# A change to a kernel

A Trainium2 kernel in Tile for eight cores. Each change is traced through the code before it is run; then its result is given, and at the end why.

## The inputs

From the reference program:

~~~python
kernel_name = 'mk_adaln_d1_jaxref_r8_272dc4'
~~~

The reference program's inputs, by name, type and shape, before any split over the cores:

~~~text
L0_attn_x: bfloat16 [8, 256, 256]
L0_attn_rms1_w: bfloat16 [256]
L0_attn_rms2_w: bfloat16 [256]
L0_attn_Wq: bfloat16 [256, 1536]
L0_attn_Wk: bfloat16 [256, 1536]
L0_attn_Wv: bfloat16 [256, 3072]
L0_attn_Wa: bfloat16 [256, 32]
L0_attn_Wb: bfloat16 [256, 32]
L0_attn_Wg: bfloat16 [256, 3072]
L0_attn_dt_bias: bfloat16 [32]
L0_attn_A_log: bfloat16 [32]
L0_attn_conv_q_w: bfloat16 [1536, 4]
L0_attn_conv_k_w: bfloat16 [1536, 4]
L0_attn_conv_v_w: bfloat16 [3072, 4]
L0_attn_gnorm_w: bfloat16 [96]
L0_attn_Wo: bfloat16 [3072, 256]
L0_attn_W1: bfloat16 [256, 704]
L0_attn_W3: bfloat16 [256, 704]
L0_attn_W2: bfloat16 [704, 256]
L0_ffn_gate_w: bfloat16 [256, 8]
L0_ffn_w1: bfloat16 [8, 256, 128]
L0_ffn_b1: bfloat16 [8, 128]
L0_ffn_w2: bfloat16 [8, 128, 256]
L0_ffn_b2: bfloat16 [8, 256]
L0_ffn_shared_w1: bfloat16 [256, 256]
L0_ffn_shared_b1: bfloat16 [256]
L0_ffn_shared_w2: bfloat16 [256, 256]
L0_ffn_shared_b2: bfloat16 [256]
L0_c: bfloat16 [8, 256]
L0_wmod: bfloat16 [256, 1536]
~~~

## The kernel

This version passes the check below.

~~~python
from contextlib import ExitStack
from concourse import bass, mybir
F32 = mybir.dt.float32
BF = mybir.dt.bfloat16
I32 = mybir.dt.int32
AF = mybir.ActivationFunctionType
ALU = mybir.AluOpType
AX = mybir.AxisListType
CORES = ("core_a", "core_b", "hbm")
T, D = 256, 256
H, DK, DV = 32, 48, 96
NG, GH = 8, 4
INTER = 704
RMS_EPS = 1e-5
L2_EPS = 1e-6
LN_EPS = 1e-5
def input_shard_spec():
    return {
        "L0_attn_x": (CORES, None, None),
        "L0_c": (CORES, None),
    }
def kernel(tc, ins, outs):
    nc = tc.nc
    out = outs[0][:, :, :]
    ins = {k: v[tuple(slice(None) for _ in v.shape)] for k, v in ins.items()}
    es = ExitStack()
    with es:
        const = es.enter_context(tc.tile_pool(name="const", bufs=1))
        work = es.enter_context(tc.tile_pool(name="work", bufs=2))
        grp = es.enter_context(tc.tile_pool(name="grp", bufs=1))
        rot = es.enter_context(tc.tile_pool(name="rot", bufs=3))
        psum = es.enter_context(tc.tile_pool(name="psum", bufs=2, space=bass.MemoryType.PSUM))
        _body(tc, nc, ins, out, const, work, grp, rot, psum)
def _body(tc, nc, ins, out, const, work, grp, rot, psum):
    NOSYNC = mybir.DependencyInfo(mybir.DependencyClass.NoSync, mybir.DependencyReason.DATA)
    V, S, G, PE = nc.vector, nc.scalar, nc.gpsimd, nc.tensor
    class Bank:
        def __init__(self, shape, dtype=F32, tag="d", bufs=4):
            self.t = psum.tile(shape, dtype, name="ps_" + tag, tag=tag, bufs=bufs)
            self.last = None
        def mm(self, o, lhsT, rhs, start=True, stop=True):
            i = PE.matmul(o, lhsT=lhsT, rhs=rhs, start=start, stop=stop, skip_group_check=True)
            self._chain(i)
        def tr(self, o, in_, ident):
            self._chain(PE.transpose(o, in_, ident))
        def _chain(self, i):
            self.first = getattr(self, "first", None) or i
            if self.last is not None:
                tc.add_manual_dep(i.ins, self.last, NOSYNC, reason="bank order")
            self.last = i.ins.name
    def rsqrt(x, n, tag, e=None):
        e = e or V
        y = work.tile([128, n], F32, name=tag + "y", tag=f"rsy{n}{tag}")
        t = work.tile([128, n], F32, name=tag + "t", tag=f"rst{n}{tag}")
        e.tensor_scalar(y[:].bitcast(I32), x.bitcast(I32), -0.5, 1597463007.0, ALU.mult, ALU.add)
        for it in range(2):
            if e is V:
                e.tensor_tensor(t[:], x, y[:], ALU.mult)
                e.scalar_tensor_tensor(t[:], t[:], -0.5, y[:], ALU.mult, ALU.mult)
                e.scalar_tensor_tensor(x if it == 1 else y[:], t[:], 1.5, y[:], ALU.add, ALU.mult)
            else:
                e.tensor_tensor(t[:], x, y[:], ALU.mult)
                e.tensor_tensor(t[:], t[:], y[:], ALU.mult)
                e.tensor_scalar(t[:], t[:], -0.5, 1.5, ALU.mult, ALU.add)
                e.tensor_tensor(x if it == 1 else y[:], t[:], y[:], ALU.mult)
    def after(i, names):
        for x in names:
            tc.add_manual_dep(i.ins, x, NOSYNC, reason="order")
    def bc(ap, shape):
        return ap.to_broadcast(shape)
    xt = const.tile([128, 2, 256], BF, name="xt")
    xt_d = ins["L0_attn_x"][0].rearrange("(a p) d -> p a d", p=128)
    wmod = grp.tile([128, 2, 1536], BF, name="wmod", tag="wmod", bufs=1)
    wmod_d = ins["L0_wmod"].rearrange("(k p) n -> p k n", p=128)
    ct = const.tile([128, 2], BF, name="ct")
    nc.scalar.dma_start(out=ct[:], in_=ins["L0_c"][0].rearrange("(k p) -> p k", p=128))
    nc.sync.dma_start(out=xt[:], in_=xt_d)
    nc.sync.dma_start(out=wmod[:, :, 0:512], in_=wmod_d[:, :, 0:512])
    rms1 = const.tile([128, 2], BF, name="rms1")
    nc.sync.dma_start(out=rms1[:], in_=ins["L0_attn_rms1_w"].rearrange("(k p) -> p k", p=128))
    wab = const.tile([128, 2, 64], BF, name="wab")
    nc.sync.dma_start(out=wab[:, :, 0:32], in_=ins["L0_attn_Wa"].rearrange("(k p) n -> p k n", p=128))
    nc.sync.dma_start(out=wab[:, :, 32:64], in_=ins["L0_attn_Wb"].rearrange("(k p) n -> p k n", p=128))
    cwqk_in = const.tile([16, 2, 2, 192], BF, name="cwqk_in")
    nc.sync.dma_start(out=cwqk_in[:, 0], in_=ins["L0_attn_conv_k_w"].rearrange("(h r c) k -> h r (c k)", r=2, c=DK))
    nc.sync.dma_start(out=cwqk_in[:, 1], in_=ins["L0_attn_conv_q_w"].rearrange("(h r c) k -> h r (c k)", r=2, c=DK))
    alog = const.tile([128, 32], BF, name="alog")
    nc.sync.dma_start(out=alog[:], in_=bc(ins["L0_attn_A_log"].unsqueeze(0), [128, 32]))
    dtb = const.tile([128, 32], BF, name="dtb")
    nc.sync.dma_start(out=dtb[:], in_=bc(ins["L0_attn_dt_bias"].unsqueeze(0), [128, 32]))
    cwv_in = const.tile([24, 512], BF, name="cwv_in")
    nc.sync.dma_start(out=cwv_in[:], in_=ins["L0_attn_conv_v_w"].rearrange("(i p) k -> i (p k)", p=128))
    wk_d = ins["L0_attn_Wk"].rearrange("(k p) n -> p k n", p=128)
    wq_d = ins["L0_attn_Wq"].rearrange("(k p) n -> p k n", p=128)
    wv_d = ins["L0_attn_Wv"].rearrange("(k p) n -> p k n", p=128)
    wg_d = ins["L0_attn_Wg"].rearrange("(k p) n -> p k n", p=128)
    wqks = [const.tile([128, 2, 2, 2, 2, 64], BF, name=f"wqk{i}") for i in range(3)]
    def group_weights(g):
        wqk = wqks[g % 3]
        wv = grp.tile([128, 2, 384], BF, name="wv", bufs=3)
        wg = grp.tile([128, 2, 384], BF, name="wg", bufs=3)
        for w, src in enumerate((wk_d, wq_d)):
            for k in range(2):
                nc.sync.dma_start(out=wqk[:, k, w, :, :, 0:48], in_=src[:, k, g * 192:(g + 1) * 192].rearrange("p (h r c) -> p h r c", r=2, c=DK))
        nc.sync.dma_start(out=wv[:], in_=wv_d[:, :, g * 384:(g + 1) * 384])
        nc.sync.dma_start(out=wg[:], in_=wg_d[:, :, g * 384:(g + 1) * 384])
        return wqk, wv, wg
    ones = const.tile([128, 128], BF, name="ones")
    V.memset(ones[:], 1.0)
    ident = const.tile([128, 128], BF, name="ident")
    G.affine_select(out=ident[:], in_=ones[:], pattern=[[1, 128]], compare_op=ALU.is_equal, fill=0.0, base=0, channel_multiplier=-1)
    for x in wqks:
        V.memset(x[:, :, :, :, :, 48:64], 0.0)
    base = grp.tile([79, 5, 128], BF, name="base", tag="X", bufs=2)
    V.memset(base[0:64, 4], -30000.0)
    V.memset(base[64:79, 4], 1.0)
    V.memset(base[0:64, 0:4], 1.0)
    V.memset(base[64:79, 0:4], 0.0)
    G.affine_select(out=base[0:64, 4], in_=base[0:64, 4], pattern=[[1, 128]], compare_op=ALU.is_ge, fill=0.0, base=-2, channel_multiplier=-2)
    G.affine_select(out=base[0:64, 0:4], in_=base[0:64, 0:4], pattern=[[0, 4], [-1, 128]], compare_op=ALU.is_ge, fill=0.0, base=1, channel_multiplier=2)
    for a in range(3):
        G.affine_select(out=base[64:76, 0:4], in_=base[64:76, 0:4], pattern=[[-1, 4], [0, 128]], compare_op=ALU.not_equal, fill=1.0, base=-4 * a, channel_multiplier=1)
    dL = grp.tile([79, 8, 2, 128], BF, name="dL", tag="BP", bufs=3)
    dR = const.tile([79, 4, 8, 2, 128], BF, name="dR", tag="dR")
    def stats2(src, tagp):
        st = work.tile([128, 2, 6], F32, name=tagp + "st", tag="lnst")
        mv = work.tile([128, 2, 2], F32, name=tagp + "mv", tag="lnmv")
        for c in range(2):
            V.bn_stats(out=st[:, c], in_=src[:, c])
            V.bn_aggr(out=mv[:, c], in_=st[:, c])
        return mv
    def ln_scale(src, tagp):
        mv = stats2(src, tagp)
        rs = work.tile([128, 2], F32, name=tagp + "rs", tag="lnrs")
        V.tensor_scalar(rs[:], mv[:, :, 1], LN_EPS, None, ALU.add)
        rsqrt(rs[:], 2, "")
        return mv, rs
    def rms_scaled(dst, src, tagp):
        mv = stats2(src, tagp)
        ms = work.tile([128, 2], F32, name=tagp + "ms", tag="lnrs")
        V.tensor_tensor(ms[:], mv[:, :, 0], mv[:, :, 0], ALU.mult)
        V.scalar_tensor_tensor(ms[:], ms[:], RMS_EPS, mv[:, :, 1], ALU.add, ALU.add)
        rsqrt(ms[:], 2, "")
        for c in range(2):
            V.tensor_scalar(dst[:, c], src[:, c], ms[:, c:c + 1], None, ALU.mult)
    def transposed(dst, src, wcol, bcol=None):
        for k in range(2):
            b = Bank([128, 256], BF)
            for c in range(2):
                b.tr(b.t[:, c * 128:(c + 1) * 128], src[:, c, k * 128:(k + 1) * 128], ident[:])
            if bcol is None:
                i = V.tensor_scalar(dst[:, k], b.t[:], wcol[:, k:k + 1], None, ALU.mult)
            else:
                i = V.tensor_scalar(dst[:, k], b.t[:], wcol[:, k:k + 1], bcol[:, k:k + 1], ALU.mult, ALU.add)
        return [i.ins.name]
    ln_mv, ln_rs = ln_scale(xt, "ln1")
    cth = work.tile([128, 2], F32, name="cth")
    S.activation(cth[:], ct[:], AF.Tanh, scale=0.5)
    V.tensor_scalar(cth[:], cth[:], 0.5, 0.5, ALU.mult, ALU.add)
    cs = work.tile([128, 2], F32, name="cs")
    V.tensor_tensor(cs[:], cth[:], ct[:], ALU.mult)
    csb = const.tile([128, 2, 128], BF, name="csb")
    V.tensor_copy(out=csb[:], in_=bc(cs[:].unsqueeze(2), [128, 2, 128]))
    mod = const.tile([128, 6, 256], F32, name="mod")
    ea = work.tile([128, 32], F32, name="ea")
    ea_i = S.activation(ea[:], alog[:], AF.Exp)
    def mod_part(i):
        b = Bank([128, 512])
        for k in range(2):
            b.mm(b.t[:], csb[:, k], wmod[:, k, i * 512:(i + 1) * 512], start=k == 0, stop=k == 1)
        V.tensor_copy(out=mod[:, 2 * i:2 * i + 2], in_=b.t[:].rearrange("p (a d) -> p a d", a=2))
    def one_plus(i):
        V.tensor_scalar(mod[:, i], mod[:, i], 1.0, None, ALU.add)
    def clamp(i):
        both = work.tile([128, 2, 256], F32, name="clamp", tag="h2", bufs=1)
        a, s = both[:, 0], both[:, 1]
        V.scalar_tensor_tensor(a, mod[:, i], -1.0, mod[:, i], ALU.mult, ALU.max)
        V.tensor_scalar(a, a, 0.25, None, ALU.max)
        V.tensor_scalar(s, mod[:, i], 0.0, 2.0, ALU.is_ge, ALU.mult)
        V.tensor_scalar(s, s, -1.0, None, ALU.add)
        V.tensor_tensor(mod[:, i], a, s, ALU.mult)
    mod_part(0)
    one_plus(1)
    for i in range(3):
        S.copy(out=dR[:, i].rearrange("p g c t -> p (g c) t"), in_=bc(base[:, i].unsqueeze(1), [79, 16, 128]))
    spl = work.tile([128, 2], F32, name="spl")
    after(S.activation(spl[:], cth[:], AF.Softplus), [ea_i.ins.name])
    gw = {0: group_weights(0)}
    cps = Bank([128, 2, 4, 16], BF)
    cwqk = const.tile([128, 16, 2, 4], BF, name="cwqk")
    V.memset(cwqk[:], 0.0)
    for w in range(2):
        for r in range(2):
            v = cwqk_in[:, w, r].rearrange("h (c k) -> h c k", k=4)
            for k in range(4):
                cps.tr(cps.t[r * 64:r * 64 + 48, w, k], v[:, :, k], ident[0:16, 0:16])
    for r in range(2):
        V.tensor_copy(out=cwqk[r * 64:r * 64 + 48], in_=cps.t[r * 64:r * 64 + 48].rearrange("p w k h -> p h w k"))
    cps = Bank([128, 4, 24], BF)
    cwv = const.tile([128, 24, 4], BF, name="cwv")
    v = cwv_in[:].rearrange("i (c k) -> i c k", k=4)
    for k in range(4):
        cps.tr(cps.t[:, k], v[:, :, k], ident[0:24, 0:24])
    V.tensor_copy(out=cwv[:], in_=cps.t[:].rearrange("p k i -> p i k"))
    h = const.tile([128, 2, 256], F32, name="h", tag="h")
    hr = work.tile([128, 2, 256], BF, name="hr", tag="ff", bufs=1)
    for c in range(2):
        V.tensor_scalar(h[:, c], xt[:, c], ln_mv[:, c, 0:1], ln_rs[:, c:c + 1], ALU.subtract, ALU.mult)
        V.tensor_tensor(h[:, c], h[:, c], mod[:, 1], ALU.mult)
        V.tensor_tensor(h[:, c], h[:, c], mod[:, 0], ALU.add)
    rms_scaled(hr, h, "r1")
    hT = const.tile([128, 2, 256], BF, name="hT")
    rms1f = const.tile([128, 2], F32, name="rms1f")
    V.tensor_copy(out=rms1f[:], in_=rms1[:])
    transposed(hT, hr, rms1f)
    onef = work.tile([128, 128], F32, name="onef", bufs=1)
    V.memset(onef[:], 1.0)
    triu = const.tile([128, 128], F32, name="triu")
    G.affine_select(out=triu[:], in_=onef[:], pattern=[[1, 128]], compare_op=ALU.is_ge, fill=0.0, base=0, channel_multiplier=-1)
    sfx = const.tile([128, 128], F32, name="sfx")
    G.affine_select(out=sfx[:], in_=onef[:], pattern=[[-1, 128]], compare_op=ALU.is_ge, fill=0.0, base=-1, channel_multiplier=1)
    blk1 = const.tile([128, 2], BF, name="blk1")
    V.memset(blk1[:], 0.0)
    V.memset(blk1[0:64, 0:1], 1.0)
    V.memset(blk1[64:128, 1:2], 1.0)
    hsel = const.tile([128, 2, 4, 128], BF, name="hsel")
    V.memset(hsel[:], 1.0)
    hv = hsel[:].rearrange("p a s (r c) -> p a s r c", r=2)
    for a in range(2):
        G.affine_select(out=hv[:, a], in_=hv[:, a], pattern=[[-4, 4], [-1, 2], [0, 64]], compare_op=ALU.is_equal, fill=0.0, base=-2 * a, channel_multiplier=1)
    st2s = [const.tile([128, 128], BF, name=f"st2_{i}") for i in range(2)]
    for x in st2s:
        V.memset(x[:], 0.0)
    wmask = const.tile([128, 5, 64], BF, name="wmask")
    V.memset(wmask[:], -1.0)
    for n in range(5):
        wm = wmask[:, n].rearrange("p (a b) -> p a b", b=1 << n)
        G.affine_select(out=wm, in_=wm, pattern=[[-(2 << n), 64 >> n], [0, 1 << n]], compare_op=ALU.is_ge, fill=0.0, base=-(1 << n), channel_multiplier=1)
        G.affine_select(out=wm, in_=wm, pattern=[[2 << n, 64 >> n], [0, 1 << n]], compare_op=ALU.is_ge, fill=0.0, base=(2 << n) - 1, channel_multiplier=-1)
        G.affine_select(out=wm, in_=wm, pattern=[[-(2 << n), 64 >> n], [-1, 1 << n]], compare_op=ALU.not_equal, fill=1.0, base=0, channel_multiplier=1)
    NPB = 4
    pbuf = [const.tile([128, 2, 259], BF, name=f"pbuf{i}") for i in range(NPB)]
    for p in pbuf:
        V.memset(p[:, :, 0:3], 0.0)
    bab = Bank([128, 2, 64])
    for c in range(2):
        for k in range(2):
            bab.mm(bab.t[:, c], hT[:, k, c * 128:(c + 1) * 128], wab[:, k], start=k == 0, stop=k == 1)
    sp = work.tile([128, 2, 32], F32, name="sp")
    sp_in = V.tensor_tensor(sp[:], bab.t[:, :, 0:32], bc(dtb[:].unsqueeze(1), [128, 2, 32]), ALU.add)
    sp_i = S.activation(sp[:], sp[:], AF.Softplus)
    beta = const.tile([128, 2, 32], F32, name="beta")
    btmp = work.tile([128, 2, 32], F32, name="btmp", bufs=1)
    V.tensor_copy(out=btmp[:], in_=bab.t[:, :, 32:64])
    V.tensor_tensor(sp[:], sp[:], bc(ea[:].unsqueeze(1), [128, 2, 32]), ALU.mult)
    after(V.tensor_copy(out=dL[:].rearrange("p g c t -> p (g c) t"), in_=bc(base[:, 4].unsqueeze(1), [79, 16, 128])), [sp_in.ins.name])
    after(V.tensor_copy(out=dR[:, 3].rearrange("p g c t -> p (g c) t"), in_=bc(base[:, 3].unsqueeze(1), [79, 16, 128])), [sp_in.ins.name])
    g3 = work.tile([128, 2, 3, 4, 8], F32, name="g3", bufs=1)
    for c in range(2):
        V.tensor_scalar(g3[:, c], bc(sp[:, c].rearrange("p (g i) -> p i g", i=4).unsqueeze(1), [128, 3, 4, 8]), -1.0, -88.0, ALU.mult, ALU.max)
    bG = Bank([96, 2, 128])
    for c in range(2):
        bG.mm(bG.t[:, c], g3[:, c].rearrange("p a i g -> p (a i g)"), triu[:])
    bcum = Bank([128, 2, 32])
    for c, m in ((0, sfx), (1, triu)):
        bcum.mm(bcum.t[:, c], m[:], g3[:, c, 0].rearrange("p i g -> p (i g)"))
    par = work.tile([96, 2, 128], BF, name="gpart", bufs=1)
    r1 = work.tile([96, 2, 128], F32, name="gr1", bufs=1)
    mid = work.tile([96, 2, 128], BF, name="gmid", bufs=1)
    V.tensor_copy(out=par[:], in_=bG.t[:])
    V.tensor_tensor(r1[:], bG.t[:], par[:], ALU.subtract)
    V.tensor_copy(out=mid[:], in_=r1[:])
    V.tensor_tensor(r1[64:96], r1[64:96], mid[64:96], ALU.subtract)
    V.tensor_copy(out=par[32:64], in_=mid[32:64])
    V.tensor_copy(out=par[64:96], in_=r1[64:96])
    npar = work.tile([96, 2, 128], BF, name="npar", bufs=1)
    npar_i = V.tensor_scalar(npar[:], par[:], -1.0, None, ALU.mult)
    for i in range(3):
        rows = slice(32 * i, 32 * i + 32)
        nc.sync.dma_start(out=dR[76 + i:77 + i].rearrange("p i g c t -> p (i g) (c t)"), in_=par[rows].rearrange("p c t -> p (c t)"))
        nc.scalar.dma_start(out=dL[64 + 4 * i:68 + 4 * i].rearrange("p g c t -> p g (c t)"), in_=npar[rows].rearrange("p c t -> p (c t)"))
    Wbuf = [[const.tile([128, 8, 128], BF, name=f"Wn{i}_{n}") for n in range(7)] for i in range(2)]
    for i in range(2):
        for n in range(7):
            after(V.tensor_copy(out=Wbuf[i][n][:], in_=bc(ident[:].unsqueeze(1), [128, 8, 128])), [npar_i.ins.name])
    ecum = const.tile([128, 2, 32], F32, name="ecum")
    cume = work.tile([128, 2, 32], F32, name="cume", bufs=1)
    V.tensor_copy(out=cume[:].rearrange("p c (g i) -> p c i g", i=4), in_=bcum.t[:].rearrange("p c (i g) -> p c i g", i=4))
    E = const.tile([128, 32, 2, 128], BF, name="E", tag="E")
    last_exp = None
    early_silu = []
    e_first = []
    def decay_group(g):
        nonlocal last_exp
        for c in range(2):
            h0 = g * GH
            b = Bank([128, 4, 128])
            b.mm(b.t[:], dL[:, g, c], dR[:, :, g, c])
            if g == 0:
                e_first.append(b.last)
            last_exp = S.activation(E[:, h0:h0 + 4, c], b.t[:], AF.Exp)
            if g == 0 and c == 0:
                after(last_exp, early_silu)
            G.affine_select(out=E[:, h0:h0 + 4, c], in_=E[:, h0:h0 + 4, c], pattern=[[0, 4], [1, 128]],
                            compare_op=ALU.is_ge, fill=0.0, base=0, channel_multiplier=-1)
    S.activation(beta[:], btmp[:], AF.Tanh, scale=0.5)
    V.tensor_scalar(beta[:], beta[:], 0.5, 0.5, ALU.mult, ALU.add)
    gw[1] = group_weights(1)
    gw[2] = group_weights(2)
    nc.sync.dma_start(out=wmod[:, :, 512:1536], in_=wmod_d[:, :, 512:1536])
    wo = const.tile([128, 24, 256], BF, name="wo")
    wo_d = ins["L0_attn_Wo"].rearrange("(i p) n -> p i n", p=128)
    for i in range(2):
        nc.sync.dma_start(out=wo[:, i * 12:(i + 1) * 12], in_=wo_d[:, i * 12:(i + 1) * 12])
    gnw = const.tile([128, 3], BF, name="gnw")
    gn_d = ins["L0_attn_gnorm_w"].unsqueeze(1)
    for i, p0, p1, c0 in ((0, 0, 96, 0), (0, 96, 128, 0), (1, 0, 64, 32), (1, 64, 128, 0), (2, 0, 32, 64), (2, 32, 128, 0)):
        nc.sync.dma_start(out=gnw[p0:p1, i:i + 1], in_=gn_d[c0:c0 + p1 - p0])
    rms2 = const.tile([128, 2], BF, name="rms2")
    nc.sync.dma_start(out=rms2[:], in_=ins["L0_attn_rms2_w"].rearrange("(k p) -> p k", p=128))
    rms2f = const.tile([128, 2], F32, name="rms2f")
    V.tensor_copy(out=rms2f[:], in_=rms2[:])
    def fold_gnorm():
        gnf = const.tile([128, 3], F32, name="gnf")
        V.tensor_copy(out=gnf[:], in_=gnw[:])
        wov = wo[:].rearrange("p (a i) n -> p a i n", i=3)
        for i in range(3):
            V.tensor_scalar(wov[:, :, i], wov[:, :, i], gnf[:, i:i + 1], None, ALU.mult)
    pcnt = [0]
    def next_p():
        pcnt[0] += 1
        return pbuf[pcnt[0] % NPB]
    oacc = const.tile([128, 2, 256], F32, name="oacc")
    st = [dict() for _ in range(NG)]
    def silu(out, in_):
        i = S.activation(out, in_, AF.Silu)
        if last_exp is None:
            after(i, [sp_i.ins.name])
            early_silu.append(i.ins.name)
        else:
            after(i, [last_exp.ins.name])
    def conv(g):
        me = st[g]
        wqk, wv, wg = gw.pop(g)
        kq = me["kq"] = grp.tile([128, 2, 8, 128], BF, name="kq", tag="kq", bufs=4)
        bss = Bank([128, 2, 4, 2], tag="s", bufs=1)
        hs = slice(g * GH, (g + 1) * GH)
        ps, pv = [None] * 2, []
        def diag(out, w, n):
            G.affine_select(out=out, in_=bc(w.unsqueeze(2), [128, n, 128]), pattern=[[0, n], [1, 128]],
                            compare_op=ALU.is_equal, fill=0.0, base=0, channel_multiplier=-1)
        def qk_project(hl):
            b = Bank([128, 2, 256], tag="pc", bufs=3)
            for w in range(2):
                for k in range(2):
                    b.mm(b.t[:, w], wqk[:, k, w, hl].rearrange("p r c -> p (r c)"), hT[:, k], start=k == 0, stop=k == 1)
            if g == 1:
                after(b.first, e_first)
            p = ps[hl] = next_p()
            S.copy(out=p[:, :, 3:259], in_=b.t[:])
        def qk_conv(hl):
            hp = g * 2 + hl
            dg = rot.tile([128, 8, 128], BF, name="dgqk", tag="dgqk", bufs=2)
            diag(dg[:], cwqk[:, hp].rearrange("p w k -> p (w k)"), 8)
            p = ps[hl]
            cb = Bank([128, 2, 256], tag="pc", bufs=3)
            for w in range(2):
                for k in range(4):
                    cb.mm(cb.t[:, w], dg[:, w * 4 + k], p[:, w, k:k + 256], start=k == 0, stop=k == 3)
            silu(kq[:, hl, 0:4].rearrange("p s t -> p (s t)"), cb.t[:].rearrange("p w t -> p (w t)"))
            sq = rot.tile([128, 4, 128], BF, name="sq", bufs=1)
            V.tensor_tensor(sq[:], kq[:, hl, 0:4], kq[:, hl, 0:4], ALU.mult)
            for s in range(4):
                bss.mm(bss.t[:, hl, s], sq[:, s], blk1[:])
        if g == 0:
            qk_project(0)
            qk_project(1)
        for hl in range(2):
            if g:
                qk_project(hl)
            qk_conv(hl)
            yield
        e = G if g else V
        rk = grp.tile([128, 2, 2, 2], F32, name="rk", bufs=2)
        V.tensor_scalar(rk[:], bss.t[:, :, 0:2].rearrange("p h c r -> p c h r"), L2_EPS, None, ALU.add)
        epsq = me["epsq"] = grp.tile([128, 2, 4], F32, name="epsq", bufs=4)
        V.tensor_scalar(epsq[:].rearrange("p c (h r) -> p c h r", r=2), bss.t[:, :, 2:4].rearrange("p h c r -> p c h r"),
                        L2_EPS, float(DK) * RMS_EPS, ALU.add, ALU.mult)
        rsqrt(rk[:].rearrange("p c h r -> p (c h r)"), 8, "rk", e)
        rkf = rk[:].rearrange("p c h r -> p c (h r)")
        brk = grp.tile([128, 2, 4], F32, name="brk", bufs=2)
        e.tensor_tensor(brk[:], beta[:, :, hs], rkf, ALU.mult)
        stp = st2s[g % 2]
        st2 = stp[:, 0:16].rearrange("p (s h) -> p s h", s=4)
        e.tensor_tensor(st2[:, 0:2], brk[:], rkf, ALU.mult)
        e.tensor_tensor(st2[:, 2], st2[:, 1], ecum[:, 1, hs], ALU.mult)
        e.tensor_copy(out=st2[:, 3], in_=ecum[:, 1, hs])
        vt = me["vt"] = grp.tile([128, 2, 384], BF, name="vt", bufs=3)
        gt = me["gt"] = grp.tile([128, 2, 384], BF, name="gt", bufs=3)
        def v_project():
            for js in ((0, 1), (2,)):
                b = Bank([128, 2, 256], tag="pc", bufs=3)
                for w, j in enumerate(js):
                    for k in range(2):
                        b.mm(b.t[:, w], wv[:, k, j * 128:(j + 1) * 128], hT[:, k], start=k == 0, stop=k == 1)
                p = next_p()
                S.copy(out=p[:, 0:len(js), 3:259], in_=b.t[:, 0:len(js)])
                pv.extend(p[:, w] for w in range(len(js)))
        def scales_turned():
            bst = Bank([128, 128], BF, tag="pc", bufs=3)
            bst.tr(bst.t[:], stp[:], ident[:])
            st2T = grp.tile([128, 128], BF, name="st2T", bufs=2)
            V.tensor_copy(out=st2T[:], in_=bst.t[:])
            return st2T
        def qk_scale(hl, st2T):
            b = Bank([128, 4, 128], tag="pc", bufs=3)
            for s in range(4):
                b.mm(b.t[:, s], hsel[:, hl, s], st2T[:])
            V.tensor_tensor(kq[:, hl, 4:6], kq[:, hl, 0:2], b.t[:, 0:2], ALU.mult)
            V.tensor_tensor(kq[:, hl, 6:8], kq[:, hl, 1:4:2], b.t[:, 2:4], ALU.mult)
        def v_scale():
            for c in range(2):
                vv = vt[:, c].rearrange("p (h v) -> p h v", v=DV)
                G.tensor_tensor(vv, vv, bc(brk[:, c].unsqueeze(2), [128, 4, DV]), ALU.mult)
        if g == 0:
            t2 = scales_turned()
            for hl in range(2):
                qk_scale(hl, t2)
            yield
        dvs = []
        for j in range(3):
            dv = rot.tile([128, 4, 128], BF, name="dgv", tag="dgv", bufs=4)
            diag(dv[:], cwv[:, g * 3 + j], 4)
            dvs.append(dv)
        v_project()
        yield
        for c in range(2):
            cb = Bank([128, 384], tag="pc", bufs=3)
            for j in range(3):
                for k in range(4):
                    cb.mm(cb.t[:, j * 128:(j + 1) * 128], pv[j][:, c * 128 + k:c * 128 + k + 128], dvs[j][:, k], start=k == 0, stop=k == 3)
            if g == 0:
                after(cb.first, e_first)
            silu(vt[:, c], cb.t[:])
            yield
        for c in range(2):
            b = Bank([128, 384], tag="pc", bufs=3)
            for k in range(2):
                b.mm(b.t[:], hT[:, k, c * 128:(c + 1) * 128], wg[:, k], start=k == 0, stop=k == 1)
            silu(gt[:, c], b.t[:])
        if g + 3 < NG:
            gw[g + 3] = group_weights(g + 3)
        yield
        if g == 0:
            v_scale()
            yield
            return
        t2 = scales_turned()
        v_scale()
        yield
        for hl in range(2):
            qk_scale(hl, t2)
            yield
    def delta(g):
        me = st[g]
        kq, vt, gt, epsq = me["kq"], me["vt"], me["gt"], me["epsq"]
        hs = slice(g * GH, (g + 1) * GH)
        X = grp.tile([128, 8, 128], BF, name="X", bufs=2)
        Y = grp.tile([128, 8, 128], BF, name="Y", bufs=3)
        idv = ident[:].rearrange("p (a w) -> p a w", w=2)
        id0, id1 = (bc(idv[:, :, w].unsqueeze(1), [128, 8, 64]) for w in range(2))
        G.tensor_copy(out=X[:, :, 1::2], in_=id1)
        G.tensor_copy(out=Y[:, :, 0::2], in_=id0)
        BP = grp.tile([128, GH, 2, 2, 128], BF, name="BP", tag="BP", bufs=3)
        for hl in range(2):
            for r in range(2):
                b = Bank([128, 2, 2, 128])
                for c in range(2):
                    b.mm(b.t[:, c], kq[r * 64:(r + 1) * 64, hl, c], kq[r * 64:(r + 1) * 64, hl, 2 + c:6:2])
                hh = 2 * hl + r
                V.tensor_tensor(BP[:, hh], b.t[:], bc(E[:, g * GH + hh].unsqueeze(2), [128, 2, 2, 128]), ALU.mult)
            bd = BP[:, 2 * hl:2 * hl + 2].rearrange("p h c w t -> p (h c) w t")[:, :, 1]
            G.affine_select(out=bd, in_=bd, pattern=[[0, 4], [1, 128]], compare_op=ALU.not_equal, fill=1.0, base=0, channel_multiplier=-1)
            yield
        parts = [slice(0, 4), slice(4, 8)] if g == NG - 1 else [slice(0, 8)]
        pcopy = V.tensor_copy if g == 0 else S.copy
        for n in range(7):
            bsz = 1 << n
            nb = 64 // bsz
            Wn = Wbuf[g % 2][n]
            def half(t, which, q=slice(None)):
                return t.rearrange("p q (a w b) -> p q a w b", w=2, b=bsz)[:, q, :, which]
            def flat(t, q=slice(None)):
                return t[:, q].rearrange("p q (a b) -> p q a b", b=bsz)
            b = Bank([128, 8, 64])
            for qs in parts:
                nq = qs.stop - qs.start
                for q in range(qs.start, qs.stop):
                    rhs = idv[:, :, 0].unsqueeze(2) if n == 0 else half(X[:], 0, q)
                    b.mm(b.t[:, q].rearrange("p (a b) -> p a b", b=bsz), BP[:, q // 2, q % 2, 1], rhs)
                if n < 5:
                    V.tensor_tensor(half(Wn[:], 0, qs), flat(b.t[:], qs), bc(wmask[:, n].rearrange("p (a b) -> p a b", b=bsz).unsqueeze(1), [128, nq, nb, bsz]), ALU.mult)
                else:
                    for a in range(nb):
                        rows = slice((2 * a + 1) * bsz, (2 * a + 2) * bsz)
                        S.activation(half(Wn[:], 0, qs)[rows, :, a], flat(b.t[:], qs)[rows, :, a], AF.Copy, scale=-1.0)
            if n == 0:
                for qs in parts:
                    pcopy(out=X[:, qs, 0::2], in_=Wn[:, qs, 0::2])
            elif n < 6:
                bx = Bank([128, 8, 64])
                for qs in parts:
                    for q in range(qs.start, qs.stop):
                        bx.mm(bx.t[:, q].rearrange("p (a b) -> p a b", b=bsz), Y[:, q], half(Wn[:], 0, q))
                    if n < 5:
                        pcopy(out=half(X[:], 0, qs), in_=flat(bx.t[:], qs))
                    else:
                        for a in range(nb):
                            r2 = slice((2 * a + 1) * bsz, (2 * a + 2) * bsz)
                            pcopy(out=half(X[:], 0, qs)[r2, :, a], in_=flat(bx.t[:], qs)[r2, :, a])
            by = Bank([128, 8, 64])
            for qs in parts:
                for q in range(qs.start, qs.stop):
                    rhs = idv[:, :, 1].unsqueeze(2) if n == 0 else half(Y[:], 1, q)
                    by.mm(by.t[:, q].rearrange("p (a b) -> p a b", b=bsz), Wn[:, q], rhs)
                if n < 5:
                    if n in (0, 4):
                        V.tensor_copy(out=half(Y[:], 1, qs), in_=flat(by.t[:], qs))
                    else:
                        pcopy(out=half(Y[:], 1, qs), in_=flat(by.t[:], qs))
                else:
                    for a in range(nb):
                        r1 = slice(2 * a * bsz, (2 * a + 1) * bsz)
                        V.tensor_copy(out=half(Y[:], 1, qs)[r1, :, a], in_=flat(by.t[:], qs)[r1, :, a])
            yield
        dl = grp.tile([128, 2, 4, DV], BF, name="dl", bufs=2)
        b = Bank([128, 4, DV])
        for q in range(4):
            b.mm(b.t[:, q], Y[:, q * 2], vt[:, 0, q * DV:(q + 1) * DV])
        S.copy(out=dl[:, 0], in_=b.t[:])
        bk = Bank([128, 2, 128], BF)
        for hl in range(2):
            bk.tr(bk.t[:, hl], kq[:, hl, 0], ident[:])
        kt = grp.tile([128, 4, 64], BF, name="kt", bufs=2)
        V.tensor_tensor(kt[:], bk.t[:].rearrange("p h (r c) -> p (h r) c", c=64), bc(ecum[:, 0, hs].unsqueeze(2), [128, 4, 64]), ALU.mult)
        S1 = grp.tile([128, 2, 2, DV], BF, name="S1", bufs=2)
        G.memset(S1[:].bitcast(F32), 0.0)
        og = grp.tile([128, 2, 384], BF, name="og", bufs=2)
        oss = grp.tile([128, 2, 4], F32, name="oss", bufs=2)
        ogT = me["ogT"] = grp.tile([128, 3, 2, 128], BF, name="ogT", bufs=2)
        fast = g >= NG - 2
        last = g == NG - 1
        def outputs(c):
            b = Bank([128, 4, DV])
            for q in range(4):
                if c == 1 and q % 2 == 0:
                    b.mm(b.t[:, q:q + 2], kq[:, q // 2, 7], S1[:, q // 2], start=True, stop=False)
                b.mm(b.t[:, q], BP[:, q, c, 0], dl[:, c, q], start=c == 0, stop=True)
            osq = work.tile([128, 4, DV], BF, name="osq")
            S.activation(osq[:], b.t[:], AF.Square)
            V.tensor_reduce(oss[:, c], osq[:], AX.X, ALU.add)
            V.tensor_tensor(og[:, c], b.t[:].rearrange("p q v -> p (q v)"), gt[:, c], ALU.mult)
        def normed(cs):
            x = oss[:, cs].rearrange("p c h -> p (c h)")
            V.scalar_tensor_tensor(oss[:, cs], oss[:, cs], 1.0 / DV, epsq[:, cs], ALU.mult, ALU.add)
            rsqrt(x, 4 * (cs.stop - cs.start), "o", V if fast else G)
            for c in range(cs.start, cs.stop):
                ogv = og[:, c].rearrange("p (h v) -> p h v", v=DV)
                (V if fast else G).tensor_tensor(ogv, ogv, bc(oss[:, c].unsqueeze(2), [128, 4, DV]), ALU.mult)
        def turned(cs):
            b = Bank([128, 3, 2, 128], BF)
            for c in range(cs.start, cs.stop):
                for i in range(3):
                    b.tr(b.t[:, i, c], og[:, c, i * 128:(i + 1) * 128], ident[:])
            S.copy(out=ogT[:, :, cs], in_=b.t[:, :, cs])
        def projected(cs):
            gs = (g,) if fast else (g - 1, g) if g % 2 == 1 else ()
            n = 3 * len(gs)
            if n:
                b = Bank([128, 2, 256])
                for c in range(cs.start, cs.stop):
                    for i in range(n):
                        b.mm(b.t[:, c], st[gs[i // 3]]["ogT"][:, i % 3, c], wo[:, gs[0] * 3 + i], start=i == 0, stop=i == n - 1)
                    V.tensor_tensor(oacc[:, c], (h if g == 1 else oacc)[:, c], b.t[:, c], ALU.add)
        c0, c1, c01 = slice(0, 1), slice(1, 2), slice(0, 2)
        yield
        b = Bank([128, 2, 2 * DV])
        for hl in range(2):
            b.mm(b.t[:, hl], kt[:, 2 * hl:2 * hl + 2].rearrange("p r c -> p (r c)"), dl[:, 0, 2 * hl:2 * hl + 2].rearrange("p r v -> p (r v)"))
        V.tensor_copy(out=S1[0:64, :, 0], in_=b.t[0:64, :, 0:DV])
        S.copy(out=S1[64:128, :, 1], in_=b.t[64:128, :, DV:2 * DV])
        if last:
            outputs(0)
        yield
        rhs1 = grp.tile([128, 384], BF, name="rhs1", bufs=2)
        b = Bank([128, 2, 2 * DV])
        for hl in range(2):
            b.mm(b.t[:, hl], kq[:, hl, 6], S1[:, hl].rearrange("p r v -> p (r v)"))
        V.tensor_tensor(rhs1[:], vt[:, 1], b.t[:].rearrange("p q v -> p (q v)"), ALU.subtract)
        if last:
            normed(c0)
        yield
        b = Bank([128, 4, DV])
        for q in range(4):
            b.mm(b.t[:, q], Y[:, q * 2 + 1], rhs1[:, q * DV:(q + 1) * DV])
        S.copy(out=dl[:, 1], in_=b.t[:])
        if last:
            turned(c0)
            yield
            outputs(1)
            yield
            projected(c0)
            live.append(ffn(0))
            normed(c1)
            yield
            turned(c1)
            yield
            projected(c1)
            live.append(ffn(1))
            yield
            return
        yield
        outputs(0)
        outputs(1)
        yield
        normed(c01)
        yield
        if not fast:
            yield
        turned(c01)
        yield
        projected(c01)
        yield
    modT = const.tile([128, 2, 2], F32, name="modT")
    def late_mod():
        for i in (2, 5):
            b = Bank([128, 256])
            for k in range(2):
                b.mm(b.t[:], csb[:, k], wmod[:, k, i * 256:(i + 1) * 256], start=k == 0, stop=k == 1)
            V.tensor_copy(out=mod[:, i], in_=b.t[:])
            yield
        b = Bank([128, 2, 2])
        for i in range(2):
            for d in range(2):
                for k in range(2):
                    c0 = (3 + i) * 256 + d * 128
                    b.mm(b.t[:, i, d:d + 1], wmod[:, k, c0:c0 + 128], csb[:, k, 0:1], start=k == 0, stop=k == 1)
        V.tensor_copy(out=modT[:], in_=b.t[:])
        V.tensor_scalar(modT[:, 1], modT[:, 1], 1.0, None, ALU.add)
        clamp(2)
        clamp(5)
        yield
        V.tensor_tensor(w2[:], w2[:], bc(mod[:, 2].unsqueeze(1), [128, 6, 256]), ALU.mult)
        yield
        nc.sync.dma_start(out=we2[:, 0:8], in_=ins["L0_ffn_w2"].rearrange("e p n -> p e n"))
        nc.sync.dma_start(out=we2[:, 8:10], in_=ins["L0_ffn_shared_w2"].rearrange("(e p) n -> p e n", p=128))
        yield
        for _ in range(6):
            yield
        for e in range(0, 10, 5):
            V.tensor_tensor(we2[:, e:e + 5], we2[:, e:e + 5], bc(mod[:, 5].unsqueeze(1), [128, 5, 256]), ALU.mult)
            yield
        V.tensor_tensor(b2[:], b2[:], mod[:, 5], ALU.mult)
        yield
    first = conv(0)
    next(first)
    next(first)
    after(S.activation(ecum[:], cume[:], AF.Exp), early_silu)
    decay_group(0)
    next(first)
    lead = delta(0)
    decay_group(1)
    next(lead)
    decay_group(2)
    next(lead)
    decay_group(3)
    decay_group(4)
    next(lead)
    decay_group(5)
    decay_group(6)
    decay_group(7)
    next(lead)
    late = const.tile([128, 8192], BF, name="late", tag="dR")
    w13 = late[:, 0:3072].rearrange("p (w k n) -> p w k n", w=2, k=2)
    V.memset(w13[:, :, :, INTER:768], 0.0)
    nc.sync.dma_start(out=w13[:, 0, :, 0:INTER], in_=ins["L0_attn_W1"].rearrange("(k p) n -> p k n", p=128))
    nc.sync.dma_start(out=w13[:, 1, :, 0:INTER], in_=ins["L0_attn_W3"].rearrange("(k p) n -> p k n", p=128))
    gwt = const.tile([128, 2, 8], BF, name="gwt")
    nc.sync.dma_start(out=gwt[:], in_=ins["L0_ffn_gate_w"].rearrange("(k p) n -> p k n", p=128))
    late1 = late[:, 4096:8192]
    we1 = late1[:, 0:2560].rearrange("p (k e n) -> p k e n", k=2, e=10)
    w2 = late1[:, 2560:4096].rearrange("p (i n) -> p i n", i=6)
    for k in range(2):
        nc.sync.dma_start(out=we1[:, k, 0:8], in_=ins["L0_ffn_w1"].rearrange("e (k p) n -> k p e n", p=128)[k])
        nc.sync.dma_start(out=we1[:, k, 8:10], in_=ins["L0_ffn_shared_w1"].rearrange("(k p) (e n) -> k p e n", p=128, n=128)[k])
    nc.sync.dma_start(out=w2[:, 0:5], in_=ins["L0_attn_W2"][0:640].rearrange("(i p) n -> p i n", p=128))
    V.memset(w2[64:128, 5], 0.0)
    nc.sync.dma_start(out=w2[0:64, 5], in_=ins["L0_attn_W2"][640:704])
    b1in = const.tile([128, 128], BF, name="b1in")
    V.memset(b1in[:], 0.0)
    nc.sync.dma_start(out=b1in[0:8], in_=ins["L0_ffn_b1"][:, :])
    nc.sync.dma_start(out=b1in[8:10], in_=ins["L0_ffn_shared_b1"].rearrange("(e n) -> e n", n=128))
    b2 = const.tile([128, 256], BF, name="b2")
    V.memset(b2[:], 0.0)
    nc.sync.dma_start(out=b2[0:8], in_=ins["L0_ffn_b2"][:, :])
    nc.sync.dma_start(out=b2[8:9], in_=ins["L0_ffn_shared_b2"].unsqueeze(0))
    gatep = [const.tile([128, 128], BF, name=f"gatep{c}") for c in range(2)]
    for x in gatep:
        V.memset(x[:], 0.0)
        V.memset(x[:, 8:9], 1.0)
    def ffn(c):
        tok = slice(c * 128, (c + 1) * 128)
        def scale1(src, eps, rms):
            st = work.tile([128, 6], F32, name="lnst1")
            mv = work.tile([128, 2], F32, name="lnmv1")
            rs = work.tile([128, 1], F32, name="lnrs1")
            V.bn_stats(out=st[:], in_=src)
            V.bn_aggr(out=mv[:], in_=st[:])
            if rms:
                V.tensor_tensor(rs[:], mv[:, 0:1], mv[:, 0:1], ALU.mult)
                V.scalar_tensor_tensor(rs[:], rs[:], eps, mv[:, 1:2], ALU.add, ALU.add)
            else:
                V.tensor_scalar(rs[:], mv[:, 1:2], eps, None, ALU.add)
            rsqrt(rs[:], 1, "")
            return mv, rs
        def turn(dst, src, w, sh=None):
            b = Bank([128, 2, 128], BF)
            for k in range(2):
                b.tr(b.t[:, k], src[:, k * 128:(k + 1) * 128], ident[:])
            for k in range(2):
                if sh is None:
                    V.tensor_scalar(dst[:, k], b.t[:, k], w[:, k:k + 1], None, ALU.mult)
                else:
                    V.tensor_scalar(dst[:, k], b.t[:, k], w[:, k:k + 1], sh[:, k:k + 1], ALU.mult, ALU.add)
        _, rs = scale1(oacc[:, c], RMS_EPS, True)
        ff = work.tile([128, 256], BF, name="ffc")
        V.tensor_scalar(ff[:], oacc[:, c], rs[:], None, ALU.mult)
        ffT = work.tile([128, 2, 128], BF, name="ffTc")
        turn(ffT, ff, rms2f)
        V.tensor_tensor(x1[:, c], oacc[:, c], mod[:, 2], ALU.mult)
        V.tensor_tensor(x1[:, c], x1[:, c], xt[:, c], ALU.add)
        yield
        for i0 in range(0, 6, 2):
            b = Bank([128, 2, 2, 128], tag="pc", bufs=3)
            for j in range(2):
                i = i0 + j
                for w in range(2):
                    for k in range(2):
                        b.mm(b.t[:, w, j], w13[:, w, k, i * 128:(i + 1) * 128], ffT[:, k], start=k == 0, stop=k == 1)
            sl = work.tile([128, 2, 128], BF, name="sl")
            S.activation(sl[:], b.t[:, 0], AF.Silu)
            V.tensor_tensor(hid[:, i0:i0 + 2, tok], sl[:], b.t[:, 1], ALU.mult)
            if i0 == 2:
                yield
        yield
        b = Bank([128, 256])
        for i in range(6):
            b.mm(b.t[:], hid[:, i, tok], w2[:, i], start=i == 0, stop=i == 5)
        V.tensor_tensor(x1[:, c], x1[:, c], b.t[:], ALU.add)
        yield
        mv, rs = scale1(x1[:, c], LN_EPS, False)
        h2b = work.tile([128, 256], BF, name="h2c")
        V.tensor_scalar(h2b[:], x1[:, c], mv[:, 0:1], rs[:], ALU.subtract, ALU.mult)
        h2T = work.tile([128, 2, 128], BF, name="h2Tc")
        turn(h2T, h2b, modT[:, 1], modT[:, 0])
        yield
        bl = Bank([128, 8])
        for k in range(2):
            bl.mm(bl.t[:], h2T[:, k], gwt[:, k], start=k == 0, stop=k == 1)
        lg = work.tile([128, 8], F32, name="lg")
        V.tensor_copy(out=lg[:], in_=bl.t[:])
        top = work.tile([128, 8], F32, name="top")
        V.max(out=top[:], in_=lg[:])
        th = work.tile([128, 1], F32, name="th")
        V.tensor_tensor(th[:], top[:, 0:1], top[:, 1:2], ALU.subtract)
        S.activation(th[:], th[:], AF.Tanh, scale=0.5)
        ehs = []
        for e0 in (0, 4, 8):
            ne = min(4, 10 - e0)
            b = Bank([128, 4, 128], tag="pc", bufs=3)
            for j in range(ne):
                for k in range(2):
                    b.mm(b.t[:, j], we1[:, k, e0 + j], h2T[:, k], start=k == 0, stop=False)
                b.mm(b.t[:, j], b1in[:], bc(ident[:, e0 + j:e0 + j + 1], [128, 128]), start=False, stop=True)
            S.activation(he[:, e0:e0 + ne, tok], b.t[:, 0:ne], AF.Gelu)
        p2 = work.tile([128, 1], F32, name="p2")
        V.tensor_scalar(p2[:], th[:], -0.5, 0.5, ALU.mult, ALU.add)
        ga = work.tile([128, 8], F32, name="ga")
        V.tensor_scalar(ga[:], lg[:], top[:, 0:1], th[:], ALU.is_ge, ALU.mult)
        V.tensor_scalar(ga[:], ga[:], p2[:], None, ALU.add)
        gates = gatep[c]
        V.scalar_tensor_tensor(gates[:, 0:8], lg[:], top[:, 1:2], ga[:], ALU.is_ge, ALU.mult)
        yield
        bt = Bank([128, 128], BF)
        bt.tr(bt.t[:], gates[:], ident[:])
        gT = work.tile([128, 128], BF, name="gT")
        V.tensor_copy(out=gT[:], in_=bt.t[:])
        for e0 in (0, 4):
            bg = Bank([128, 4, 128])
            for j in range(4):
                bg.mm(bg.t[:, j], bc(gates[:, e0 + j:e0 + j + 1], [128, 128]), ident[:])
            V.tensor_tensor(he[:, e0:e0 + 4, tok], he[:, e0:e0 + 4, tok], bg.t[:], ALU.mult)
        yield
        b = Bank([128, 256])
        b.mm(b.t[:], gT[:], b2[:], start=True, stop=False)
        for e in (8, 9, 0, 1, 2, 3, 4, 5, 6, 7):
            b.mm(b.t[:], he[:, e, tok], we2[:, e], start=False, stop=e == 7)
        mine = const.tile([128, 256], BF, name=f"mine{c}")
        V.tensor_tensor(mine[:], b.t[:], x1[:, c], ALU.add)
        yield
        with tc.collective(replica_groups=[list(range(8))], shared_outs=[every[c]], sems=1) as cc:
            (recv,) = cc.sems
            cc.remote_dma_broadcast_einops(every[c], mine[:], remote_sem=recv, repeat="R p f -> S p R f")
            cc.wait_inc(recv, 16, acquire=[every[c]])
        nc.sync.dma_start(out=out[:, tok].rearrange("r p d -> p r d"), in_=every[c])
        yield
    conv_at = {1: 0, 2: 6, 3: 12, 4: 18, 5: 24, 6: 29, 7: 33}
    delta_at = {1: 8, 2: 14, 3: 20, 4: 26, 5: 32, 6: 37, 7: 41}
    live = [lead, first]
    slot = 0
    extra = late_mod()
    while True:
        live += [conv(g) for g, at in conv_at.items() if at == slot]
        live += [delta(g) for g, at in delta_at.items() if at == slot]
        if slot == 6:
            fold_gnorm()
        if slot == 18:
            live.append(extra)
        if slot == 22:
            we2 = grp.tile([128, 10, 256], BF, name="we2", tag="wmod", bufs=1)
        if slot == 48:
            x1 = const.tile([128, 2, 256], F32, name="x1", tag="h")
            tail = const.tile([128, 8192], BF, name="tail", tag="E")
            hid = tail[:, 6656:8192].rearrange("p (i t) -> p i t", i=6)
            he = tail[:, 4096:6656].rearrange("p (e t) -> p e t", e=10)
            every = [tail[:, c * 2048:(c + 1) * 2048].rearrange("p (r f) -> p r f", r=8) for c in range(2)]
        if not live:
            break
        for x in list(live):
            if next(x, live) is live:
                live.remove(x)
        slot += 1
~~~

## The check

Each version is built for the chip and then run in the instruction-level simulator with its race detector on. The run must end, and the outputs must be finite and agree with the reference within bounds. A version can fail by a data race, a semaphore race, a deadlock, NaN or inf, wrong values, a read of memory that it has not written, or a refusal by the build. The simulator fills memory that was never written with NaN and refuses most reads of bytes that still belong to an earlier tile. Tile gives a tile its slot at its first write; tiles of one tag take their slots in the order in which the code first writes them, while other ready work may be reordered; a deadlock over slots is found when the kernel is built.

## Change 1, to the kernel above

~~~diff
--- before.py
+++ after.py
@@ -34,6 +34,7 @@
 def _body(tc, nc, ins, out, const, work, grp, rot, psum):
     NOSYNC = mybir.DependencyInfo(mybir.DependencyClass.NoSync, mybir.DependencyReason.DATA)
     V, S, G, PE = nc.vector, nc.scalar, nc.gpsimd, nc.tensor
+    seen = []
     class Bank:
         def __init__(self, shape, dtype=F32, tag="d", bufs=4):
             self.t = psum.tile(shape, dtype, name="ps_" + tag, tag=tag, bufs=bufs)
@@ -45,6 +46,7 @@
             self._chain(PE.transpose(o, in_, ident))
         def _chain(self, i):
             self.first = getattr(self, "first", None) or i
+            seen.append(i.ins.name)
             if self.last is not None:
                 tc.add_manual_dep(i.ins, self.last, NOSYNC, reason="bank order")
             self.last = i.ins.name
@@ -275,17 +277,12 @@
     V.tensor_copy(out=par[64:96], in_=r1[64:96])
     npar = work.tile([96, 2, 128], BF, name="npar", bufs=1)
     npar_i = V.tensor_scalar(npar[:], par[:], -1.0, None, ALU.mult)
-    for i in range(3):
-        rows = slice(32 * i, 32 * i + 32)
-        nc.sync.dma_start(out=dR[76 + i:77 + i].rearrange("p i g c t -> p (i g) (c t)"), in_=par[rows].rearrange("p c t -> p (c t)"))
-        nc.scalar.dma_start(out=dL[64 + 4 * i:68 + 4 * i].rearrange("p g c t -> p g (c t)"), in_=npar[rows].rearrange("p c t -> p (c t)"))
+    row_in = nc.sync.dma_start(out=dR[76:79].rearrange("p i g c t -> p (i g) (c t)"), in_=par[:].rearrange("(p q) c t -> p q (c t)", p=3))
+    nc.scalar.dma_start(out=dL[64:76].rearrange("p g c t -> p g (c t)"), in_=npar[:].rearrange("(p g) c t -> p g (c t)", g=8))
     Wbuf = [[const.tile([128, 8, 128], BF, name=f"Wn{i}_{n}") for n in range(7)] for i in range(2)]
-    for i in range(2):
-        for n in range(7):
-            after(V.tensor_copy(out=Wbuf[i][n][:], in_=bc(ident[:].unsqueeze(1), [128, 8, 128])), [npar_i.ins.name])
     ecum = const.tile([128, 2, 32], F32, name="ecum")
     cume = work.tile([128, 2, 32], F32, name="cume", bufs=1)
-    V.tensor_copy(out=cume[:].rearrange("p c (g i) -> p c i g", i=4), in_=bcum.t[:].rearrange("p c (i g) -> p c i g", i=4))
+    cume_i = V.tensor_copy(out=cume[:].rearrange("p c (g i) -> p c i g", i=4), in_=bcum.t[:].rearrange("p c (i g) -> p c i g", i=4))
     E = const.tile([128, 32, 2, 128], BF, name="E", tag="E")
     last_exp = None
     early_silu = []
@@ -310,19 +307,15 @@
     nc.sync.dma_start(out=wmod[:, :, 512:1536], in_=wmod_d[:, :, 512:1536])
     wo = const.tile([128, 24, 256], BF, name="wo")
     wo_d = ins["L0_attn_Wo"].rearrange("(i p) n -> p i n", p=128)
-    for i in range(2):
-        nc.sync.dma_start(out=wo[:, i * 12:(i + 1) * 12], in_=wo_d[:, i * 12:(i + 1) * 12])
     gnw = const.tile([128, 3], BF, name="gnw")
     gn_d = ins["L0_attn_gnorm_w"].unsqueeze(1)
-    for i, p0, p1, c0 in ((0, 0, 96, 0), (0, 96, 128, 0), (1, 0, 64, 32), (1, 64, 128, 0), (2, 0, 32, 64), (2, 32, 128, 0)):
-        nc.sync.dma_start(out=gnw[p0:p1, i:i + 1], in_=gn_d[c0:c0 + p1 - p0])
     rms2 = const.tile([128, 2], BF, name="rms2")
     nc.sync.dma_start(out=rms2[:], in_=ins["L0_attn_rms2_w"].rearrange("(k p) -> p k", p=128))
     rms2f = const.tile([128, 2], F32, name="rms2f")
     V.tensor_copy(out=rms2f[:], in_=rms2[:])
-    def fold_gnorm():
+    def fold_gnorm(point):
         gnf = const.tile([128, 3], F32, name="gnf")
-        V.tensor_copy(out=gnf[:], in_=gnw[:])
+        after(V.tensor_copy(out=gnf[:], in_=gnw[:]), point)
         wov = wo[:].rearrange("p (a i) n -> p a i n", i=3)
         for i in range(3):
             V.tensor_scalar(wov[:, :, i], wov[:, :, i], gnf[:, i:i + 1], None, ALU.mult)
@@ -665,21 +658,35 @@
     first = conv(0)
     next(first)
     next(first)
+    fill = bc(ident[:].unsqueeze(1), [128, 8, 128])
+    for n in range(2):
+        after(V.tensor_copy(out=Wbuf[0][n][:], in_=fill), [cume_i.ins.name])
+    for n in range(2, 6):
+        after(S.copy(out=Wbuf[0][n][:], in_=fill), early_silu)
+    for n in range(5):
+        G.tensor_copy(out=Wbuf[1][n][:], in_=fill)
     after(S.activation(ecum[:], cume[:], AF.Exp), early_silu)
     decay_group(0)
+    decay_group(1)
+    decay_group(2)
     next(first)
+    V.tensor_copy(out=Wbuf[0][6][:], in_=fill)
+    decay_group(3)
     lead = delta(0)
-    decay_group(1)
     next(lead)
-    decay_group(2)
+    decay_group(4)
+    decay_group(5)
     next(lead)
-    decay_group(3)
-    decay_group(4)
-    next(lead)
-    decay_group(5)
     decay_group(6)
     decay_group(7)
+    for n in range(5, 7):
+        after(V.tensor_copy(out=Wbuf[1][n][:], in_=fill), [last_exp.ins.name])
     next(lead)
+    next(lead)
+    for i in range(2):
+        after(nc.sync.dma_start(out=wo[:, i * 12:(i + 1) * 12], in_=wo_d[:, i * 12:(i + 1) * 12]), [row_in.ins.name])
+    for i, p0, p1, c0 in ((0, 0, 96, 0), (0, 96, 128, 0), (1, 0, 64, 32), (1, 64, 128, 0), (2, 0, 32, 64), (2, 32, 128, 0)):
+        nc.sync.dma_start(out=gnw[p0:p1, i:i + 1], in_=gn_d[c0:c0 + p1 - p0])
     late = const.tile([128, 8192], BF, name="late", tag="dR")
     w13 = late[:, 0:3072].rearrange("p (w k n) -> p w k n", w=2, k=2)
     V.memset(w13[:, :, :, INTER:768], 0.0)
@@ -823,7 +830,7 @@
         live += [conv(g) for g, at in conv_at.items() if at == slot]
         live += [delta(g) for g, at in delta_at.items() if at == slot]
         if slot == 6:
-            fold_gnorm()
+            fold_gnorm(seen[-1:])
         if slot == 18:
             live.append(extra)
         if slot == 22:
~~~

### Trace

1. The hunks, in order.
- `seen = []` and `seen.append(i.ins.name)` record the name of every PE instruction.
- The three `dR`/`dL` row DMAs on each queue become one apiece, with the partition axes of `par` and `npar` split.
- The fourteen `Wbuf` fills leave their place, and the `cume` copy gets the name `cume_i`.
- The `wo` and `gnw` DMAs move behind four `next(lead)` steps.
- `fold_gnorm` takes `point`.
- In the lead-in, fills go to V, S and G, and the decay groups are reordered.
- Slot 6 calls `fold_gnorm(seen[-1:])`.

No tag, `bufs` value or tile shape changes.

2. Row DMA values for `dR`. The columns of `g3` are `(a i g)`, so row 32a+8i+g of `par` holds part a of head i in group g. The old line sent rows 32a..32a+31 to partition 76+a in `(i g)` order. The new source is `par[:].rearrange("(p q) c t -> p q (c t)", p=3)`, where p=a and q=8i+g, and the target `dR[76:79]` is [3,32,256]. First p=0,q=0: row 0 goes to partition 76, i=0, g=0. Middle p=1,q=9: row 41 goes to 77, i=1, g=1. Last p=2,q=31: row 95 goes to 78, i=3, g=7. This is the same map, 3·32·256 elements on both sides.

3. Row DMA values for `dL`. The old target was `dL[64+4i:68+4i]`, so partition 64+4a+i and column g took row 32a+8i+g. The new `"(p g) c t -> p g (c t)"` with g=8 gives row 8p+g with p=4a+i, in 0..11. Row 0 goes to partition 64, row 41 (p=5,g=1) to 69, and row 95 (p=11,g=7) to 75. The map is equal again. Row 78 of `dR` and row 75 of `dL` are still covered, and the base copies fill the rest.

4. Is the new source legal as an SBUF operand? Its dims are 32 rows ×3, one row ×32, 256 elements ×1. A non-leading dim steps whole partitions. The Trainium skill's DMA rules warn that such an SBUF-side pattern builds and runs, but that the DGE takes the partition from dim 0 only, so data is mis-addressed. If the pattern goes out unreduced, partition 0 would be read along its own row: q=31 lies 31·512 = 15872 bytes behind the start of `par`, in other tiles. That would give foreign data or NaN.

5. Correction of scope for step 4. The warning's example, `(k p) f -> p k f`, interchanges the two parts. Here the split keeps order: a step of 32 rows ×3 around a step of 1 row ×32 is one run of 96 rows with step 1. Likewise 8 rows ×12 around 1 row ×8 is 96 rows. Both reduce exactly to [row,96],[1,256], with the partition in dim 0 alone. The target keeps its partitions in dim 0 as written: [3,32,256] and [12,8,256]. Source and target dims of unequal rank are already paired by the old lines, [4,8,256] against [32,256]. Whether the builder folds the split is not in the printed lines. This stays the open risk, not a proven fault.

6. Are all fourteen fills still written before use? V writes `Wbuf[0][0..1]`, S writes `[0][2..5]`, V writes `[0][6]`; G writes `[1][0..4]`, and V writes `[1][5..6]`. That makes 2+4+1+5+2 = 14. The first reader is `delta(0)` at n=0, the third `next(lead)`, and all `Wbuf[0]` fills precede it in code. `Wbuf[1]` is first touched by `delta(1)` at slot 8. Every access is through the tile, so Tile tracks the order across V, S and G.

7. Operands of the fills. `fill` is a bf16 SBUF broadcast of `ident`, and the outputs are bf16 SBUF. GpSimd touches no PSUM here. `G.tensor_copy` of broadcast `ident` parts already appears in `delta`, and `S.copy` with a broadcast appears for `dR`.

8. Names at use. After two `next(first)`, `qk_conv(0)` and `qk_conv(1)` have each called `silu` with `last_exp` None, so `early_silu` holds two names. `last_exp` is set by group 7 before the `[1][5..6]` fills. `cume_i` and `row_in` are assigned earlier in `_body`. `npar_i` is left unused.

9. Do the new edges close a cycle? `cume_i`→V fills, `early_silu`→S copies, and `row_in`→`wo` DMAs each stay on one engine or queue and point forward. `last_exp`→V fill and PE→`gnf` copy cross engines with NoSync: they order the scheduling and promise no completion. No data needs them, since the fill reads only `ident`, and the `gnf` copy reads `gnw`, whose DMA is a tracked writer. At slot 6 `seen[-1:]` is a matmul or transpose traced in slot 5 or before, so that edge points backward in code. No cycle arises.

10. PSUM slots. Tags give d 4, pc 3, s 1, which is eight banks. Groups 0, 1 and 2 take six d tiles before the third `next(first)`, each freed by its own exp. The first of those exps needs `early_silu`, already traced with pc tiles. The third `next(first)` reads `bss` and uses pc. Group 3 adds two, `lead` hl=0 two, groups 4 and 5 four, hl=1 two, groups 6 and 7 four, then n=0 and n=1. Each evacuation needs only earlier code: `BP` for hl=0 reads `E` of heads 0 and 1, group 0. The chain always drains.

11. Does an early decay read something unwritten? `decay_group(g)` reads `dL` and `dR`, which are complete at code level before `conv(0)`. `ecum` is issued before the third `next(first)`, which reads it in `st2`. The order is sound.

12. Reuse of slots. `late` takes tag `dR` after group 7, with all its readers earlier in code. `BP` has three slots: `dL`, `delta(0)`, `delta(1)`; `delta(2)` takes the slot of `dL`, long dead. `tail` takes `E` at slot 48 as before. `next(lead)` still occurs four times before `late`, so the loop's schedule is unmoved.

13. `wo` and `gnw`. The DMAs are written before slot 6, and `fold_gnorm` scales `wo` afterwards; `projected` first reads it later still. The six `gnw` pieces still cover 128×3.

14. Weighing. Values, fills, names, PSUM slots and edges all close. The riskiest new access is the split-partition source of the two row DMAs. What closes it is that `(p q)` and `(p g)` keep row order and fold to 96 consecutive partitions. Should they go out unfolded and be taken as the chip takes them, a read of other tiles' bytes would come first. The forecast is a pass, with that doubt kept.

Verdict before the run: it passes the check (chance of passing: 66 in 100).

### Result

The version read memory that it had not written, or went out of bounds.

~~~text
concourse.bass_interp.WorkerFailure: Worker process crashed during simulation: 1 (exit code 1), 2 (exit code 1), 3 (exit code 1), 4 (exit code 1), 5 (exit code 1), 6 (exit code 1), 7 (exit code 1), 8 (exit code 1)
Worker 1 raised ValueError: npar_354: access pattern [[2048, 12], [1, 2048]] at element offset 0, with 2-byte elements, spans bytes [0, 4096) of each partition, counted from the tensor's first byte there, but the tensor's bytes there are [0, 512). On trn2 a run past the end does not wrap into the next partition: it lands on whatever is allocated after the tensor in the same one. Keep the access inside the tensor, or allocate one tensor that covers the whole range
(The other workers' errors are in this exception's `raised`, and on stderr.)
~~~

## Trying a fix

Step 4 found this fault. In `npar_354`'s pattern, 2048 is the 8-row `p` step; `g` folded with `(c t)` into 8·256 = 2048 elements, 4096 bytes against a row's 512. `par` has the same slip, 32·256. Sources need all 96 partitions in dim 0.

~~~diff
--- before.py
+++ after.py
@@ -278,6 +278,6 @@
     npar = work.tile([96, 2, 128], BF, name="npar", bufs=1)
     npar_i = V.tensor_scalar(npar[:], par[:], -1.0, None, ALU.mult)
-    row_in = nc.sync.dma_start(out=dR[76:79].rearrange("p i g c t -> p (i g) (c t)"), in_=par[:].rearrange("(p q) c t -> p q (c t)", p=3))
-    nc.scalar.dma_start(out=dL[64:76].rearrange("p g c t -> p g (c t)"), in_=npar[:].rearrange("(p g) c t -> p g (c t)", g=8))
+    row_in = nc.sync.dma_start(out=dR[76:79].rearrange("p i g c t -> p (i g) (c t)"), in_=par[:].rearrange("p c t -> p (c t)"))
+    nc.scalar.dma_start(out=dL[64:76].rearrange("p g c t -> p g (c t)"), in_=npar[:].rearrange("p c t -> p (c t)"))
     Wbuf = [[const.tile([128, 8, 128], BF, name=f"Wn{i}_{n}") for n in range(7)] for i in range(2)]
     ecum = const.tile([128, 2, 32], F32, name="ecum")
~~~

Each source becomes 96 rows of 256 elements with the partition in dim 0, so no run passes 512 bytes. Row order is unchanged: 3·32·256 and 12·8·256 both equal 96·256. The passing kernel already paired [4, 8, 256] with [32, 256], so the unequal ranks should be accepted. The remaining doubt is a fault in the reordered lead-in that this early crash hid; the trace found none there. Chance of passing: 85 in 100.

The patched version passed the check.

The run confirms that both sources, flattened only over `c t`, build, stay in bounds and give outputs that agree with the reference; the patched version was not run on a chip. The patch cures the fault and keeps one row DMA per queue, so no part of the change is given up. The `par` and `npar` hunks were run together, so neither is proven alone. The reordered lead-in passed in the same run.

## Why change 1 failed

The rule that decides the case is in the message, and the Trainium skill's DMA page agrees: an SBUF operand takes its partition from dim 0 only, and later steps run inside that partition's row. Before the change, the loop sliced `par[rows]` and `npar[rows]`, 32 partitions each, so dim 0 stepped one row.

A chip would be harmed: by the skill page such a DMA builds, runs and takes unrelated SBUF bytes, so `dL` and `dR` would hold foreign data. Not run.

The trace in hindsight. Step 4 reached the cause: it quoted the rule and computed where q=31 would be read for `par`, 31·512 = 15872 bytes along one partition. Step 5 undid it. It took "one run of 96 rows with step 1" as a fold to `[row,96],[1,256]`, assuming that the builder would join the two partition dims. The inner dims are contiguous in flat numbering too, and that was the join the builder made. No line promises the other fold. The page's warning covers any non-leading dim of an SBUF source that steps whole partitions, order-preserving or not.

Step 5 also called this an open risk, yet step 14 says that the fold closes it, and in the same paragraph keeps the doubt. Steps 2 and 3 checked a row map whose source side held only in flat indexing. The patched version, which pairs a plain 96-row source with the same targets, delivers that map. Step 6 has a small slip that changes nothing: `delta(1)` starts at slot 8, but its first two steps fill `BP`, so it first touches `Wbuf[1]` at slot 10.

Step 9 holds: `cume_i` and the fills after it are on V, `early_silu` and its copies on S, `row_in` and the `wo` DMAs on the sync queue, and the two edges that cross engines are named there.

To carry over. When DMAs over partition slices are merged with a rearrange, check that on the SBUF side only dim 0 of the pattern steps partitions. A split such as `(p g) c t -> p g (c t)` fails this even though it keeps row order, so compare the bytes after dim 0 with one row of the tile.
